# A change to a kernel

A Trainium2 kernel in raw Bass. Each change is traced through the code before it is run; then its result is given, and at the end why.

## The inputs

From the reference program:

~~~python
kernel_name = 'mk_vit_tower_d1_tok_img1024_r4_b50127'
~~~

The reference program's inputs, by name, type and shape:

~~~text
x: float32 [64, 3, 96, 96]
L0_tok_W: float32 [256, 768]
L0_tok_b: float32 [256]
L0_tok_class_token: float32 [1, 1, 256]
L0_tok_pos_embedding: float32 [1, 37, 256]
L0_attn_Wq: float32 [256, 256]
L0_attn_bq: float32 [256]
L0_attn_Wk: float32 [256, 256]
L0_attn_bk: float32 [256]
L0_attn_Wv: float32 [256, 256]
L0_attn_bv: float32 [256]
L0_attn_Wo: float32 [256, 256]
L0_attn_bo: float32 [256]
L0_attn_R: float32 [16, 16]
L0_ffn_rms_w: float32 [256]
L0_ffn_gate_w: float32 [8, 256]
L0_ffn_W1: float32 [8, 256, 1024]
L0_ffn_b1: float32 [8, 1024]
L0_ffn_W2: float32 [8, 1024, 256]
L0_ffn_b2: float32 [8, 256]
~~~

## The kernel

This version passes the check below. Parts that the changes do not touch are left out, as marked.

~~~python
from contextlib import ExitStack
import concourse.bass as bass
from concourse import mybir
F32 = mybir.dt.float32
F32R = mybir.dt.float32r
I32 = mybir.dt.int32
ALU = mybir.AluOpType
ACT = mybir.ActivationFunctionType
AX = mybir.AxisListType
P = 128
IMGS, N = 64, 37
T = IMGS * N
NT = -(-T // P)
D = 256
KD = D // P
PIX = 768
KP = PIX // P
HD = 16
GI = 8
NG = IMGS // GI
GC = GI * N
SL = 64
NE, FF = 8, 1024
KF = FF // P
# ... lines 25 to 40 stand in the diff
    if not isinstance(count, int) or count > 0:
        eng.wait_ge(sem, count)
def settle(eng, sem, count, settled, value):
    eng.wait_ge(settled, value)
    eng.wait_ge(sem, count)
def vit_kernel(nc, xin, w_all, Rm, tok_b, cls_tok, pos, small_d, bo, W1, b1, W2, b2, consts, ids, out):
    with ExitStack() as ctx:
        def at(name, shape, dt, offset):
# ... lines 49 to 51 left out
        arena_bytes = 212832
        base = -(-nc.sbuf_base // 32) * 32
        ctx.enter_context(nc.sbuf_tensor("arena", [P, arena_bytes // 4], F32))
        class Region:
            def __init__(self, start, end):
                self.at, self.end = start, end
            def put(self, name, shape, dt):
                size = 4
                for s in shape[1:]:
                    size *= s
                size = -(-size // 32) * 32
                t = at(name, shape, dt, base + self.at)
                self.at += size
# ... lines 65 to 93 stand in the diff
        iota = cst[:, 4 * P:5 * P]
        valid = cst[:, 5 * P:5 * P + 1]
        id1 = top.put("id1", [P, NT], F32)
        small = top.put("small", [P, (3 + 1 + NE) * KD], F32)
        b_c = small[:, 0:3 * KD].rearrange("p (a k) -> p a k", k=KD)
        rms_c = small[:, 3 * KD:4 * KD]
        gate_sb = small[:, 4 * KD:].rearrange("p (k e) -> p k e", k=KD)
        eps_ln = top.put("eps_ln", [P, 1], F32)
        eps_z = top.put("eps_z", [P, 1], F32)
        mv = top.put("mv", [P, NT, 2], F32)
        std = top.put("std", [P, NT], F32)
        rstd = top.put("rstd", [P, NT], F32)
        mvt = [top.put(f"mvt{p}", [P, 2], F32) for p in range(2)]
        bn = [top.put(f"bn{p}", [P, 6], F32) for p in range(2)]
        gidx = top.put("gidx", [P, NS], I32)
        sidx = top.put("sidx", [P, NS], I32)
        slot_score = top.put("slot_score", [P, NS], F32)
        gi = [top.put(f"gi{p}", [P, 1], I32) for p in range(2)]
# ... lines 112 to 173 stand in the diff
        rows_d = nc.dram_tensor("rows_scratch", [NT * P, 2 * D], F32).ap()
        out_rows = out.rearrange("b n d -> (b n) d")
# ... lines 176 to 197 stand in the diff
            for o in (0, 64):
                sp.dma_start(tab_raw[o:o + N, :], pos[0]).then_inc(S.tab_in, 16)
# ... lines 200 to 214 stand in the diff
            sp.wait_ge(S.rbd_zero, 1)
            for h in range(P // HD):
                sp.dma_start(rbd_raw[h * HD:(h + 1) * HD, h * HD:(h + 1) * HD], Rm).then_inc(S.r_in, 16)
            with sp.Fori(1, NT // 2) as j:
                load_x(2 * j, 0)
                load_x(2 * j + 1, 1)
            load_x(NT - 1, (NT - 1) % 2)
            def load_expert(e, done):
                sp.dma_start(wff[:, e, 0:KD * FF].rearrange("p (k f) -> p k f", k=KD),
# ... lines 224 to 248 stand in the diff
            nc.gpsimd.memset(eps_ln[:], LN_EPS).then_inc(S.zeroed, 1)
            nc.gpsimd.memset(spare[:], 0.0)
            nc.gpsimd.memset(eps_z[:], Z_EPS).then_inc(S.zeroed, 1)
            pool.wait_ge(S.w_in, 16)
            pool.wait_ge(S.w_emb_hi, 1)
# ... lines 254 to 286 stand in the diff
                after(pool, S.row_copied, t - 1)
                after(pool, row_in[p], 16 * (t // 2))
                nc.gpsimd.tensor_copy(gi[p][:], gidx[:, bass.ds(t, 1)]).then_inc(S.gi_ready, 1)
                pool.wait_ge(S.gi_ready, t + 1)
                nc.gpsimd.tensor_tensor(spare[:], spare[:], spare[:], ALU.add)
                nc.gpsimd.indirect_dma_start(
                    row[p][:], None, rows_d, bass.IndirectOffsetOnAxis(ap=gi[p][:, 0:1], axis=0)
                ).then_inc(row_in[p], 16)
            def scatter(t, p):
                settle(pool, S.o_ready, t + 1, S.tables, 1)
                after(pool, o_saved[p], 16 * (t // 2))
                nc.gpsimd.tensor_copy(si[p][:], sidx[:, bass.ds(t, 1)]).then_inc(S.si_ready, 1)
                pool.wait_ge(S.si_ready, t + 1)
                nc.gpsimd.tensor_tensor(spare[:], spare[:], spare[:], ALU.add)
                nc.gpsimd.indirect_dma_start(
                    out_rows, bass.IndirectOffsetOnAxis(ap=si[p][:, 0:1], axis=0), o_sb[p][:], None,
                    bounds_check=T - 1, oob_is_err=False).then_inc(o_saved[p], 16)
            def body4(t, p):
                if inside(t, NS):
                    gather(t, p)
                if inside(t - 3, NS):
                    scatter(t - 3, 1 - p)
            pipeline(pool, NS, 3, body4)
            pool.wait_ge(S.o_saved0, 16 * (NS // 2))
            pool.wait_ge(S.o_saved1, 16 * (NS // 2))
        @block.scalar
# ... lines 313 to 329 stand in the diff
                    nc.scalar.activation(std[:, p:p + 1], mvt[p][:, 1:2], ACT.Sqrt,
                                         bias=eps_ln[:, 0:1]).then_inc(S.std_ready, 1)
                j = i - 3
                if inside(j, NT):
                    act.wait_ge(S.xhat_T, j + 1)
                    nc.scalar.copy(xn_hi[:, :, bass.ds(j * P, P)],
                                   bk(3 - p)[:, 0:D].rearrange("p (k t) -> p k t", k=KD)).then_inc(S.xn_hi_ready, 1)
                if isinstance(i, int) and i == 2:
                    act.wait_ge(S.w_in, 32)
                    nc.scalar.copy(wq_hi[:].rearrange("p a k d -> p (a k d)"), w_raw[:, WEMB:QC]).then_inc(S.w_hi, 1)
                    nc.scalar.copy(wo_hi[:].rearrange("p k d -> p (k d)"), w_raw[:, QC:]).then_inc(S.w_hi, 1)
                    act.wait_ge(S.r_in, 16 * (P // HD))
                    nc.scalar.mul(r_hi[:], rbd_raw[:], 0.25).then_inc(S.w_hi, 1)
            pipeline(act, NT, 3, body)
            def proj(g, mm, pair, hi, hi_ready, sq, sq_ready, bias_row, free):
                act.wait_ge(mm, g + 1)
# ... lines 346 to 354 left out
            def pairs(g, js):
                for j in js:
                    act.wait_ge(S.pair_T, 4 * g + j + 1)
                    after(act, S.kv_mm, 4 * g + j - 1)
                    nc.scalar.copy(kv_t[j % 2][:], bk(6 + j % 2)).then_inc(S.pair_ready, 1)
            def attend(i, p):
# ... lines 361 to 367 left out
                if inside(g, NG):
                    proj(g, S.q_mm, 0, q_hi, S.q_hi_ready, s_q, S.sq_ready, 0, S.fq_mm)
                    proj(g, S.k_mm, 1, k_hi, S.k_hi_ready, s_k, S.sk_ready, 1, S.fk_mm)
                if inside(h, NG):
                    pairs(h, (2, 3))
                if inside(g, NG):
                    act.wait_ge(S.fq_mm, g + 1)
                    after(act, S.o_mm, g - 1)
                    nc.scalar.activation(qp[p][:], bank[0][:, :, 0:GC], ACT.Exp).then_inc(S.qp_ready, 1)
                    act.wait_ge(S.fk_mm, g + 1)
                    after(act, S.kv_mm, 4 * (g - 1))
                    nc.scalar.activation(kp[p][:, :, :, 0:N], bank[1][:, :, 0:GC].rearrange("p m (b t) -> p m b t", b=GI),
# ... lines 380 to 389 stand in the diff
            nc.scalar.activation(std[:], t19[0][:], ACT.Sqrt).then_inc(S.rt_act, 1)
            def scale_gT(i, p):
                act.wait_ge(S.gT_mm, i + 1)
                after(act, S.logits_mm, i - 1)
                for k in range(KD):
                    ins = nc.scalar.mul(gT[p][:, k, :], bk(2 + p)[:, k * P:(k + 1) * P], rms_c[:, k:k + 1])
                ins.then_inc(S.gT_ready, 1)
            pipeline(act, NT, 0, scale_gT)
            act.wait_ge(S.rt, 5)
            nc.scalar.activation(rt2[:], rt1[:], ACT.Exp).then_inc(S.rt_act, 1)
            def body4(t, p):
                if inside(t, NS):
                    act.wait_ge(S.x_T, t + 1)
                    after(act, S.s1_mm, t - 1)
                    for k in range(KD):
                        ins = nc.scalar.mul(xT[p][:, k, :], bk(6)[:, k * P:(k + 1) * P], rms_c[:, k:k + 1])
                    ins.then_inc(S.xT_ready, 1)
                t = t - 2
                if inside(t, NS):
                    act.wait_ge(S.act_T, t + 1)
                    after(act, S.s2_mm, t - 1)
                    nc.scalar.copy(actT[p][:, 0:KF // 2, :].rearrange("p k t -> p (k t)"), bk(4)).then_inc(S.actT_a, 1)
                t, p = t + 1, 1 - p
# ... lines 413 to 419 stand in the diff
            V = nc.vector
            V.memset(tab[:].bitcast(F32), 0.0).then_inc(S.tab_done, 1)
            dve.wait_ge(S.tab_in, 96)
            for o in (0, 64):
                V.tensor_tensor(tab_raw[o:o + N, :], tab_raw[o:o + N, :], tab_add[o:o + N, :],
                                ALU.add).then_inc(S.tab_sum, 1)
            dve.wait_ge(S.tab_sum, 2)
            dve.wait_ge(S.tab_done, 1)
            V.tensor_copy(tab[0:N, :], tab_raw[0:N, :])
            V.tensor_copy(tab_tmp[64:64 + N, :], tab_raw[64:64 + N, :]).then_inc(S.tab_hi, 1)
# ... lines 430 to 449 stand in the diff
                                    ALU.subtract, ALU.mult).then_inc(S.xhat_ready, 1)
                j = i - 3
                if inside(j, NT):
                    dve.wait_ge(S.xn_hi_ready, j + 1)
                    V.tensor_tensor(xn_lo[:, :, bass.ds(j * P, P)],
                                    bk(3 - p)[:, 0:D].rearrange("p (k t) -> p k t", k=KD),
                                    xn_hi[:, :, bass.ds(j * P, P)].bitcast(F32), ALU.subtract).then_inc(S.xn_lo_ready, 1)
                if isinstance(i, int) and i == 2:
                    dve.wait_ge(S.w_hi, 3)
                    V.tensor_tensor(wq_lo[:].rearrange("p a k d -> p (a k d)"), w_raw[:, WEMB:QC],
                                    wq_hi[:].rearrange("p a k d -> p (a k d)").bitcast(F32), ALU.subtract)
                    V.tensor_tensor(wo_lo[:].rearrange("p k d -> p (k d)"), w_raw[:, QC:],
# ... lines 462 to 467 stand in the diff
                dve.wait_ge(other, g + 1)
                after(dve, free, g)
                for m in range(KD):
                    ins = V.scalar_tensor_tensor(lo[:, m, :], bank[pair][:, m, 0:GC], b_c[:, bias_row, m:m + 1],
                                                 hi[:, m, :].bitcast(F32), ALU.add, ALU.subtract)
# ... lines 473 to 481 left out
            def attend(i, p):
                g, h = i, i - 1
                if inside(h, NG):
                    dve.wait_ge(S.s_copied, h + 1)
                    V.reciprocal(s_sb[:], s_sb[:]).then_inc(S.z_ready, 1)
                if inside(g, NG):
# ... lines 488 to 492 left out
                    low_part(g, 0, 0, q_hi, S.q_hi_ready, S.sq_ready, q_lo, S.q_lo_ready, S.fq_mm)
                if inside(h, NG):
                    mask_kv(h, 1 - p, 0)
                if inside(g, NG):
                    low_part(g, 1, 1, k_hi, S.k_hi_ready, S.sk_ready, k_lo, S.k_lo_ready, S.fk_mm)
                if inside(h, NG):
                    mask_kv(h, 1 - p, 1)
                    dve.wait_ge(S.z_ready, h + 1)
                    dve.wait_ge(S.o_mm, h + 1)
# ... lines 502 to 520 stand in the diff
                ins.then_inc(S.batch, 1)
                dve.wait_ge(S.batch, steps[0])
            dve.wait_ge(S.rt_act, 1)
            step(V.reciprocal(rstd[:], std[:]))
            step(V.tensor_tensor(t19[1][:], rstd[:], rstd[:], ALU.mult))
            V.tensor_tensor(t19[0][:], t19[1][:], mv[:, :, 1], ALU.mult).then_inc(S.rt_pe, 1)
            dve.wait_ge(S.rt_pe, 1)
            step(V.tensor_scalar(t19[0][:], t19[0][:], RMS_EPS, None, ALU.add))
            dve.wait_ge(S.rt_act, 2)
# ... lines 530 to 542 stand in the diff
                return x[:, :, None].broadcast_to([P, NE, NT])
            tiles_last = "p e i -> p i e"
            count = [0]
            def rstep(ins):
# ... lines 547 to 552 stand in the diff
            rstep(V.tensor_tensor(onehot[:], logit[:], it(mx), ALU.is_equal))
            prio = iota[:, NE:0:-1]
            rstep(V.tensor_tensor(onehot[:], onehot[:], ex(prio), ALU.mult))
            rstep(V.tensor_tensor(rt1[:], logit[:], it(mx), ALU.subtract))
            rstep(V.tensor_reduce(t19[0][:], onehot[:].rearrange(tiles_last), AX.X, ALU.max))
            rstep(V.tensor_tensor(onehot[:], it(t19[0]), ex(prio), ALU.is_equal))
            rstep(V.tensor_scalar(onehot[:, :, NT - 1], onehot[:, :, NT - 1], valid, None, ALU.mult))
            dve.wait_ge(S.rt_act, 3)
            rstep(V.tensor_reduce(t19[1][:], rt2[:].rearrange(tiles_last), AX.X, ALU.add))
            rstep(V.reciprocal(t19[1][:], t19[1][:]))
# ... lines 563 to 593 left out
            def hot(i, p):
                after(dve, S.hot_mm, i - 1)
                V.tensor_scalar(sp_hot[p][:], iota, t19[5][:, bass.ds(i, 1)], None, ALU.is_equal).then_inc(S.hot_ready, 1)
# ... lines 597 to 608 left out
            V.tensor_tensor(slot_score[:], bk(7)[:, 2 * NS:3 * NS], t26[2][:], ALU.add).then_inc(S.tables, 1)
            def body4(i, p):
                t = i - 2
                if inside(t, NS):
                    dve.wait_ge(S.act_T, t + 1)
                    after(dve, S.s2_mm, t - 1)
                    V.tensor_copy(actT[p][:, KF // 2:, :].rearrange("p k t -> p (k t)"), bk(5)).then_inc(S.actT_b, 1)
                t, r = i - 1, 1 - p
                if inside(t, NS):
# ... lines 618 to 620 left out
                    V.tensor_tensor(act_f[r][:].rearrange("p (a f) -> p a f", a=2), bank[r][:],
                                    b1_bc[:, bass.ds(e, 1), :].rearrange("p a (b f) -> p (a b) f", b=2),
                                    ALU.add).then_inc(S.pre_act, 1)
                t = i - 2
                if inside(t, NS):
                    e = dve.value_load(e_tile[0:1, bass.ds(t, 1)], min_val=0, max_val=NE - 1)
                    dve.wait_ge(S.s2_mm, t + 1)
                    V.tensor_tensor(y_sb[:], bk(7)[:, 0:D], b2_bc[:, bass.ds(e, 1), :].rearrange("p a d -> p (a d)"),
                                    ALU.add).then_inc(S.y_ready, 1)
                    dve.wait_ge(S.y_ready, t + 1)
                    after(dve, o_saved[p], 16 * (t // 2))
                    V.scalar_tensor_tensor(o_sb[p][:], y_sb[:], slot_score[:, bass.ds(t, 1)], h2c[p][:],
                                           ALU.mult, ALU.add).then_inc(S.o_ready, 1)
                if inside(i, NS):
                    dve.wait_ge(row_in[p], 16 * (i // 2 + 1))
                    after(dve, S.o_ready, i - 1)
                    V.tensor_copy(h2c[p][:], row[p][:, D:]).then_inc(S.row_copied, 1)
            dve.wait_ge(S.bias_in, 32)
            pipeline(dve, NS, 2, body4)
        @block.tensor
        def _(pe):
            def mm(o, lhsT, rhs, first, last):
                return nc.tensor.matmul(o, lhsT, rhs, start=first, stop=last, skip_group_check=True)
            def mm3(o, w, x, first, last):
                mm(o, w[1], x[0], first, False)
                mm(o, w[0], x[1], False, False)
                return mm(o, w[0], x[0], False, last)
            pe.wait_ge(S.w_emb_split, 1)
# ... lines 649 to 661 stand in the diff
                    after(pe, S.xn_lo_ready, j - 1)
                    for k in range(KD):
                        ins = nc.tensor.transpose(bk(2 + p)[:, k * P:(k + 1) * P], xhat[p][:, k * P:(k + 1) * P], ident)
                    ins.then_inc(S.xhat_T, 1)
            pipeline(pe, NT, 2, stage1)
            def project(g, which, pair):
                for m in range(KD):
                    for k in range(KD):
                        ins = mm3(bank[pair][:, m, 0:GC],
                                  (wq_hi[:, which, k, m * P:(m + 1) * P], wq_lo[:, which, k, m * P:(m + 1) * P]),
# ... lines 672 to 701 left out
            def attend(i, p):
# ... lines 703 to 729 left out
                if inside(g, NG):
                    pe.wait_ge(S.q_lo_ready, g + 1)
                    feature(g, 0, q_hi, q_lo, s_q).then_inc(S.fq_mm, 1)
# ... lines 733 to 735 left out
                if inside(g, NG):
                    pe.wait_ge(S.k_lo_ready, g + 1)
                    feature(g, 1, k_hi, k_lo, s_k).then_inc(S.fk_mm, 1)
                if inside(h, NG):
                    pe.wait_ge(S.kv_ready, 2 * h + 2)
                    for b in range(GI):
                        for m in range(KD):
                            c = (b // 2 % 2) * 2 * P + m * P
                            ins = mm(bk(4 + m)[:, b * N:(b + 1) * N], kv_sb[:, b // 4, b % 2, c:c + P],
                                     qp[ph][:, m, b * N:(b + 1) * N], True, True)
                    ins.then_inc(S.o_mm, 1)
            pe.wait_ge(S.w_split, 1)
            pe.wait_ge(S.blk_done, 1)
# ... lines 749 to 776 stand in the diff
            pe.wait_ge(S.payload_ready, 3)
            def table(i, p):
                pe.wait_ge(S.hot_ready, i + 1)
                first = isinstance(i, int) and i == 0
                last = isinstance(i, int) and i == NT - 1
                mm(bk(7)[:, 0:3 * NS], sp_hot[p][:], payload[:, bass.ds(i, 1), :, :].rearrange("p a c s -> p (a c s)"),
                   first, last).then_inc(S.hot_mm, 1)
            pipeline(pe, NT, 0, table)
# ... lines 785 to 792 left out
            def body4(i, p):
# ... lines 794 to 815 left out
                if inside(t, NS):
                    e = pe.value_load(e_tile[0:1, bass.ds(t, 1)], min_val=0, max_val=NE - 1)
                    after(pe, S.o_ready, t)
                    pe.wait_ge(S.actT_a, t + 1)
                    for k in range(KF):
                        if k == KF // 2:
# ... lines 822 to 830 stand in the diff
    import concourse.bacc as bacc
    from concourse.bass_utils import run_bass_kernel_spmd
# ... lines 833 to 852 left out
        np.eye(P, dtype=f), (head[:, None] == head[None, :]).astype(f),
        (np.arange(P)[:, None] < np.arange(P)[None, :]).astype(f), np.ones((P, P), f),
        np.tile(np.arange(P, dtype=f), (P, 1)),
# ... lines 856 to 875 left out
~~~

## The check

Each version is built for the chip and then run in the instruction-level simulator with its race detector on. The run must end, and the outputs must be finite and agree with the reference within bounds. A version can fail by a data race, a semaphore race, a deadlock, NaN or inf, wrong values, a read of memory that it has not written, or a refusal by the build. The simulator fills memory that was never written with NaN and refuses most reads of bytes that still belong to an earlier tile.

## Change 1, to the kernel above

~~~diff
--- before.py
+++ after.py
@@ -25,16 +25,16 @@
 NS = (T + NE * (P - 1)) // P
 LN_EPS, RMS_EPS, Z_EPS = 1e-5, 1e-6, 1e-8
 KB = 1024
-def pipeline(eng, n, skew, body, first=None):
-    lo = first or (skew + 3) // 2 * 2
-    hi = n // 2 * 2
+def pipeline(eng, n, skew, body, first=None, by=2):
+    lo = first or (skew + 1 + by) // by * by
+    hi = n // by * by
     for i in range(lo):
-        body(i, i % 2)
-    with eng.Fori(lo // 2, hi // 2) as j:
-        body(2 * j, 0)
-        body(2 * j + 1, 1)
+        body(i, i % by)
+    with eng.Fori(lo // by, hi // by) as j:
+        for u in range(by):
+            body(by * j + u, u)
     for i in range(hi, n + skew):
-        body(i, i % 2)
+        body(i, i % by)
 def inside(i, n):
     return not isinstance(i, int) or 0 <= i < n
 def after(eng, sem, count):
@@ -65,29 +65,33 @@
                 assert self.at <= self.end, (name, self.at, self.end)
                 return t
         EB = 4 * (KD * FF + KF * D)
-        half = NE // 2 * EB
         wff = at("wff", [P, NE, KD * FF + KF * D], F32, base)
-        low, mid, top = Region(0, half), Region(half, 2 * half), Region(2 * half, arena_bytes)
         WEMB = KP * D
         WQKV = 3 * KD * D
-        w_raw = low.put("w_raw", [P, WEMB + WQKV + KD * D], F32)
+        top0 = NE * EB
+        low = Region(0, 2 * EB)
         wemb_hi = low.put("wemb_hi", [P, KP, D], F32R)
         wemb_lo = low.put("wemb_lo", [P, KP, D], F32R)
         x_raw = [low.put(f"x_raw{p}", [P, KP + 1, P], F32) for p in range(2)]
         x_hi = [low.put(f"x_hi{p}", [P, KP + 1, P], F32R) for p in range(2)]
-        x_lo = [low.put(f"x_lo{p}", [P, KP, P], F32R) for p in range(2)]
         xhat = [low.put(f"xhat{p}", [P, D], F32) for p in range(2)]
-        tab_raw = low.put("tab_raw", [P, D], F32)
-        tab_add = low.put("tab_add", [P, D], F32)
-        tab = low.put("tab", [P, D], F32R)
-        tab_tmp = low.put("tab_tmp", [P, D], F32R)
+        mid = Region(2 * EB, 6 * EB)
         xn_hi = mid.put("xn_hi", [P, KD, NT * P], F32R)
         xn_lo = mid.put("xn_lo", [P, KD, NT * P], F32R)
-        wq_hi = mid.put("wq_hi", [P, 3, KD, D], F32R)
-        wq_lo = mid.put("wq_lo", [P, 3, KD, D], F32R)
-        s_q = mid.put("s_q", [P, KD, GC], F32)
-        s_k = mid.put("s_k", [P, KD, GC], F32)
         kv_t = [mid.put(f"kv_t{r}", [P, 4 * P], F32) for r in range(2)]
+        vt = [mid.put(f"vt{p}", [P, KD, GI, SL], F32) for p in range(2)]
+        s_sb = mid.put("s_sb", [P, KD, GC], F32)
+        late1 = Region(6 * EB, top0)
+        w_raw = late1.put("w_raw", [P, WEMB + WQKV + KD * D], F32)
+        x_lo = [late1.put(f"x_lo{p}", [P, KP, P], F32R) for p in range(2)]
+        tab_raw = late1.put("tab_raw", [P, D], F32)
+        tab_add = late1.put("tab_add", [P, D], F32)
+        tab = late1.put("tab", [P, D], F32R)
+        tab_tmp = late1.put("tab_tmp", [P, D], F32R)
+        late2 = Region(6 * EB, top0)
+        outT = late2.put("outT", [P, KD, NT * P], F32)
+        kv_sb = late2.put("kv_sb", [P, 2, 2, 4 * P], F32)
+        top = Region(top0, arena_bytes)
         cst = top.put("cst", [P, 5 * P + 2], F32)
         ident, mask = cst[:, 0:P], cst[:, P:2 * P]
         upper, ones = cst[:, 2 * P:3 * P], cst[:, 3 * P:4 * P]
@@ -112,62 +116,72 @@
         si = [top.put(f"si{p}", [P, 1], I32) for p in range(2)]
         spare = top.put("spare", [P, 1], F32)
         e_tile = top.put("e_tile", [P, NS], I32)
-        ffn_start = top.at
+        t19_0 = top.put("t19_0", [P, NT], F32)
+        t19_1 = top.put("t19_1", [P, NT], F32)
+        t19_2 = top.put("t19_2", [P, NT], F32)
+        h_start = top.at
         h_tok = top.put("h_tok", [P, NT, D], F32)
-        outT = top.put("outT", [P, KD, NT * P], F32)
-        wo_hi = top.put("wo_hi", [P, KD, D], F32R)
-        wo_lo = top.put("wo_lo", [P, KD, D], F32R)
-        bo_bc = top.put("bo_bc", [P, D], F32)
-        ph2_start = top.at
-        blk = top.put("blk", [P, P], F32)
-        rbd_raw = top.put("rbd_raw", [P, P], F32)
-        r_hi = top.put("r_hi", [P, P], F32R)
-        r_lo = top.put("r_lo", [P, P], F32R)
-        q_hi = top.put("q_hi", [P, KD, GC], F32R)
-        q_lo = top.put("q_lo", [P, KD, GC], F32R)
-        k_hi = top.put("k_hi", [P, KD, GC], F32R)
-        k_lo = top.put("k_lo", [P, KD, GC], F32R)
-        qp = [top.put(f"qp{p}", [P, KD, GC], F32) for p in range(2)]
-        kp = [top.put(f"kp{p}", [P, KD, GI, SL], F32) for p in range(2)]
-        low2 = Region(low.at, half)
-        vt = [low2.put(f"vt{p}", [P, KD, GI, SL], F32) for p in range(2)]
-        s_sb = low2.put("s_sb", [P, KD, GC], F32)
-        kv_sb = Region(0, 14 * KB).put("kv_sb", [P, 2, 2, 4 * P], F32)
-        top3 = Region(ph2_start, arena_bytes)
-        oh = [top3.put(f"oh{p}", [P, KD, P], F32R) for p in range(2)]
-        ol = [top3.put(f"ol{p}", [P, KD, P], F32R) for p in range(2)]
-        h2_t = [top3.put(f"h2_t{p}", [P, D], F32) for p in range(2)]
-        g_tok = [top3.put(f"g_tok{p}", [P, D], F32) for p in range(2)]
-        gT = [top3.put(f"gT{p}", [P, KD, P], F32) for p in range(2)]
+        bias_start = top.at
+        b1_bc = top.put("b1_bc", [P, NE, FF], F32)
+        b2_bc = top.put("b2_bc", [P, NE, D], F32)
+        work_start = top.at
+        ph2 = Region(bias_start, work_start)
+        wq_hi = ph2.put("wq_hi", [P, 3, KD, D], F32R)
+        wq_lo = ph2.put("wq_lo", [P, 3, KD, D], F32R)
+        blk = ph2.put("blk", [P, P], F32)
+        r_hi = ph2.put("r_hi", [P, P], F32R)
+        r_lo = ph2.put("r_lo", [P, P], F32R)
+        q_hi = ph2.put("q_hi", [P, KD, GC], F32R)
+        q_lo = ph2.put("q_lo", [P, KD, GC], F32R)
+        k_hi = ph2.put("k_hi", [P, KD, GC], F32R)
+        k_lo = ph2.put("k_lo", [P, KD, GC], F32R)
+        kp = [ph2.put(f"kp{p}", [P, KD, GI, SL], F32) for p in range(2)]
+        s_q = ph2.put("s_q", [P, KD, GC], F32)
+        work = Region(work_start, arena_bytes)
+        wo_hi = work.put("wo_hi", [P, KD, D], F32R)
+        wo_lo = work.put("wo_lo", [P, KD, D], F32R)
+        bo_split = work.put("bo_split", [P, D], F32R)
+        ones_r = work.put("ones_r", [P, P], F32R)
+        work2 = Region(work.at, arena_bytes)
+        rbd_raw = work2.put("rbd_raw", [P, P], F32)
+        bo_raw = work2.put("bo_raw", [P, D], F32)
+        bo_tmp = work2.put("bo_tmp", [P, D], F32R)
+        qp = [work2.put("qp0", [P, KD, GC], F32), mid.put("qp1", [P, KD, GC], F32)]
+        s_k = work2.put("s_k", [P, KD, GC], F32)
+        work3 = Region(work.at, arena_bytes)
+        oh = [work3.put(f"oh{p}", [P, KD, P], F32R) for p in range(4)]
+        ol = [work3.put(f"ol{p}", [P, KD, P], F32R) for p in range(4)]
+        work3b = Region(work.at, arena_bytes)
+        g_tok = [work3b.put(f"g_tok{p}", [P, D], F32) for p in range(4)]
+        gT = [work3b.put(f"gT{p}", [P, KD, P], F32) for p in range(2)]
         R = NE * NT
-        logit = top3.put("logit", [P, NE, NT], F32)
-        onehot = top3.put("onehot", [P, NE, NT], F32)
-        rt1 = top3.put("rt1", [P, NE, NT], F32)
-        rt2 = top3.put("rt2", [P, NE, NT], F32)
-        tot = top3.put("tot", [P, NE, NT], F32)
-        mx = top3.put("mx", [P, NT], F32)
-        t19 = [top3.put(f"t19_{i}", [P, NT], F32) for i in range(6)]
-        slot_i = top3.put("slot_i", [P, NT], I32)
-        st_i = top3.put("st_i", [P, NT], I32)
-        sp_i = top3.put("sp_i", [P, NT], I32)
-        t8 = [top3.put(f"t8_{i}", [P, NE], F32) for i in range(6)]
-        t8i = top3.put("t8i", [P, NE], I32)
-        t26 = [top3.put(f"t26_{i}", [P, NS], F32) for i in range(3)]
-        cmp26 = top3.put("cmp26", [P, NS, NE], F32)
-        st_hot = top3.put("st_hot", [P, NT, NS], F32)
-        sc_hi = top3.put("sc_hi", [P, NT], F32R)
-        payload = top3.put("payload", [P, NT, 3, NS], F32R)
-        sp_hot = [top3.put(f"sp_hot{p}", [P, P], F32R) for p in range(2)]
-        top4 = Region(ffn_start, arena_bytes)
-        b1_bc = top4.put("b1_bc", [P, NE, FF], F32)
-        b2_bc = top4.put("b2_bc", [P, NE, D], F32)
-        row = [top4.put(f"row{p}", [P, 2 * D], F32) for p in range(2)]
-        h2c = [top4.put(f"h2c{p}", [P, D], F32) for p in range(2)]
-        xT = [top4.put(f"xT{p}", [P, KD, P], F32) for p in range(2)]
-        act_f = [top4.put(f"act_f{p}", [P, FF], F32) for p in range(2)]
-        actT = [top4.put(f"actT{p}", [P, KF, P], F32) for p in range(2)]
-        y_sb = top4.put("y_sb", [P, D], F32)
-        o_sb = [top4.put(f"o_sb{p}", [P, D], F32) for p in range(2)]
+        rr = Region(h_start, bias_start)
+        logit = rr.put("logit", [P, NE, NT], F32)
+        onehot = rr.put("onehot", [P, NE, NT], F32)
+        rt1 = rr.put("rt1", [P, NE, NT], F32)
+        rt2 = rr.put("rt2", [P, NE, NT], F32)
+        tot = rr.put("tot", [P, NE, NT], F32)
+        mx = rr.put("mx", [P, NT], F32)
+        t19 = [t19_0, t19_1, t19_2] + [rr.put(f"t19_{i}", [P, NT], F32) for i in range(3, 6)]
+        slot_i = rr.put("slot_i", [P, NT], I32)
+        st_i = rr.put("st_i", [P, NT], I32)
+        sp_i = rr.put("sp_i", [P, NT], I32)
+        t8 = [rr.put(f"t8_{i}", [P, NE], F32) for i in range(6)]
+        t8i = rr.put("t8i", [P, NE], I32)
+        t26 = [rr.put(f"t26_{i}", [P, NS], F32) for i in range(3)]
+        cmp26 = rr.put("cmp26", [P, NS, NE], F32)
+        st_hot = rr.put("st_hot", [P, NT, NS], F32)
+        sc_hi = rr.put("sc_hi", [P, NT], F32R)
+        payload = rr.put("payload", [P, NT, 3, NS], F32R)
+        sp_hot = [rr.put(f"sp_hot{p}", [P, P], F32R) for p in range(2)]
+        ffn_a, ffn_b = Region(h_start, bias_start), Region(work_start, arena_bytes)
+        act_f = [ffn_a.put(f"act_f{p}", [P, FF], F32) for p in range(2)]
+        actT = [ffn_a.put(f"actT{p}", [P, KF, P], F32) for p in range(2)]
+        h2c = [ffn_a.put(f"h2c{p}", [P, D], F32) for p in range(2)]
+        y_sb = ffn_a.put("y_sb", [P, D], F32)
+        row = [ffn_b.put(f"row{p}", [P, 2 * D], F32) for p in range(2)]
+        xT = [ffn_b.put(f"xT{p}", [P, KD, P], F32) for p in range(2)]
+        o_sb = [ffn_b.put(f"o_sb{p}", [P, D], F32) for p in range(2)]
         bank = [ctx.enter_context(nc.psum_tensor(f"bank{i}", [P, 2, 512], F32)) for i in range(4)]
         def bk(i):
             return bank[i // 2][:, i % 2, :]
@@ -176,22 +190,24 @@
         s = {}
         for name in (
             "w_in tab_in cst_in zeroed w_emb_hi w_emb_split w_hi w_split tab_sum tab_hi tab_lo tab_done blk_done rbd_zero r_in "
-            "x_in0 x_in1 x_hi_ready x_lo_ready emb_mm h_ready bn_done var_ready std_ready rstd_ready xhat_ready "
-            "xhat_T xn_hi_ready xn_lo_ready bo_added "
+            "x_in0 x_in1 x_hi_ready x_lo_ready emb_half emb_mm h_ready bn_done var_ready std_ready rstd_ready xhat_ready "
+            "xhat_T xn_hi_ready xn_lo_ready tail_zero bo_hi bo_ready "
             "v_mm q_mm k_mm v_ready q_hi_ready q_lo_ready sq_ready k_hi_ready k_lo_ready sk_ready fq_mm fk_mm "
             "qp_ready kp_ready pair_T pair_ready kv_mm kv_ready z_ready s_mm o_mm s_copied out_ready "
-            "oh_ready ol_ready wo_mm h2_ready h2_bn h2_mv h2_kept mv_ready batch g_ready g_saved0 g_saved1 h2_saved gT_mm gT_ready logits_mm "
+            "oh_ready ol_ready wo_mm h2_bn h2_mv h2_kept mv_ready batch g_ready g_saved0 g_saved1 g_saved2 g_saved3 h2_saved gT_mm gT_ready logits_mm "
             "rt rt_act rt_pe hot_ready hot_mm payload_ready table_mm tables "
-            "wff_low wff_high bias_in "
+            "wff_in bias_in "
             "gi_ready si_ready row_in0 row_in1 row_copied x_T xT_ready s1_mm pre_act act_ready act_T actT_a actT_b s2_mm y_ready o_ready "
             "o_saved0 o_saved1"
         ).split():
             s[name] = sem(name)
         S = type("S", (), s)
-        x_in, g_saved = [S.x_in0, S.x_in1], [S.g_saved0, S.g_saved1]
+        x_in, g_saved = [S.x_in0, S.x_in1], [S.g_saved0, S.g_saved1, S.g_saved2, S.g_saved3]
         row_in, o_saved = [S.row_in0, S.row_in1], [S.o_saved0, S.o_saved1]
         block = ctx.enter_context(nc.Block())
         QC = WEMB + WQKV
+        CST = 16 * 5
+        HB = KP // 2
         @block.sync
         def _(sp):
             sp.dma_start(w_raw[:, 0:WEMB], w_all[:, 0:WEMB]).then_inc(S.w_in, 16)
@@ -200,15 +216,15 @@
                 sp.dma_start(tab_add[o:o + 1, :], cls_tok[0]).then_inc(S.tab_in, 16)
                 sp.dma_start(tab_add[o + 1:o + N, :], tok_b[None, :].broadcast_to([N - 1, D])).then_inc(S.tab_in, 16)
             def load_x(i, p):
-                after(sp, S.x_hi_ready, i - 1)
-                after(sp, S.x_lo_ready, i - 1)
+                after(sp, S.x_lo_ready, 2 * (i - 1))
                 sp.dma_start(x_raw[p][:], xin[bass.ds(i, 1)].rearrange("a p k t -> (a p) k t")
                              if not isinstance(i, int) else xin[i]).then_inc(x_in[p], 16)
             load_x(0, 0)
             sp.dma_start(cst[:], consts).then_inc(S.cst_in, 16)
             sp.dma_start(id1[:], ids).then_inc(S.cst_in, 16)
             sp.dma_start(small[:], small_d).then_inc(S.cst_in, 16)
-            sp.dma_start(bo_bc[:], bo[None, :].broadcast_to([P, D])).then_inc(S.cst_in, 16)
+            for o in (0, 64):
+                sp.dma_start(bo_raw[o:o + 1, :], bo[None, :]).then_inc(S.cst_in, 16)
             load_x(1, 1)
             sp.wait_ge(S.w_in, 16)
             sp.dma_start(w_raw[:, WEMB:], w_all[:, WEMB:]).then_inc(S.w_in, 16)
@@ -224,25 +240,20 @@
                              W1[e].rearrange("(k p) f -> p k f", p=P)).then_inc(done, 16)
                 sp.dma_start(wff[:, e, KD * FF:].rearrange("p (k d) -> p k d", k=KF),
                              W2[e].rearrange("(k p) d -> p k d", p=P)).then_inc(done, 16)
+            sp.wait_ge(S.xn_lo_ready, NT)
+            load_expert(0, S.wff_in)
+            load_expert(1, S.wff_in)
             sp.wait_ge(S.out_ready, NG)
-            for e in range(NE):
-                load_expert(e, S.wff_low if e < NE // 2 else S.wff_high)
-            sp.wait_ge(S.h2_kept, NT)
-            sp.dma_start(rows_d[:, D:].rearrange("(i p) d -> p i d", p=P), h_tok[:]).then_inc(S.h2_saved, 16)
-            def save_g(i, p):
-                after(sp, S.g_ready, i + 1)
-                sp.dma_start(rows_d[bass.ds(i * P, P), 0:D], g_tok[p][:]).then_inc(g_saved[p], 16)
-            pipeline(sp, NT, 0, save_g)
-            sp.wait_ge(S.h2_saved, 16)
-            sp.wait_ge(S.g_saved0, 16 * ((NT + 1) // 2))
-            sp.wait_ge(S.g_saved1, 16 * (NT // 2))
-            sp.wait_ge(S.tables, 1)
+            for e in range(2, 6):
+                load_expert(e, S.wff_in)
             sp.dma_start(b1_bc[:], b1[None].broadcast_to([P, NE, FF])).then_inc(S.bias_in, 16)
             sp.dma_start(b2_bc[:], b2[None].broadcast_to([P, NE, D])).then_inc(S.bias_in, 16)
+            sp.wait_ge(S.ol_ready, NT)
+            load_expert(6, S.wff_in)
+            load_expert(7, S.wff_in)
         @block.gpsimd
         def _(pool):
             nc.gpsimd.memset(rbd_raw[:], 0.0).then_inc(S.rbd_zero, 1)
-            nc.gpsimd.memset(outT[:, :, T:], 0.0).then_inc(S.zeroed, 1)
             for p in range(2):
                 nc.gpsimd.memset(kp[p][:, :, :, N:], 0.0).then_inc(S.zeroed, 1)
                 nc.gpsimd.memset(vt[p][:, :, :, N:], 0.0).then_inc(S.zeroed, 1)
@@ -254,33 +265,33 @@
             nc.gpsimd.tensor_tensor(wemb_lo[:].rearrange("p k d -> p (k d)"), w_raw[:, 0:WEMB],
                                     wemb_hi[:].rearrange("p k d -> p (k d)").bitcast(F32),
                                     ALU.subtract).then_inc(S.w_emb_split, 1)
-            pool.wait_ge(S.cst_in, 64)
+            pool.wait_ge(S.cst_in, CST)
             def body(i, p):
-                if inside(i, NT):
-                    settle(pool, S.x_hi_ready, i + 1, S.cst_in, 64)
-                    after(pool, S.emb_mm, i - 1)
-                    nc.gpsimd.tensor_tensor(x_lo[p][:], x_raw[p][:, 0:KP, :], x_hi[p][:, 0:KP, :].bitcast(F32),
+                for h in range(2):
+                    settle(pool, S.x_hi_ready, 2 * i + h + 1, S.cst_in, CST)
+                    after(pool, S.emb_mm if h else S.emb_half, i - 1)
+                    ks = slice(h * HB, h * HB + HB)
+                    nc.gpsimd.tensor_tensor(x_lo[p][:, ks, :], x_raw[p][:, ks, :], x_hi[p][:, ks, :].bitcast(F32),
                                             ALU.subtract).then_inc(S.x_lo_ready, 1)
-                j = i - 3
-                if inside(j, NT):
-                    settle(pool, S.xhat_ready, j + 1, S.cst_in, 64)
-                    hj = h_tok[:, bass.ds(j, 1), :].rearrange("p a d -> p (a d)")
-                    nc.gpsimd.tensor_tensor(hj, hj, bo_bc[:], ALU.add).then_inc(S.bo_added, 1)
-            pipeline(pool, NT, 3, body)
+            pipeline(pool, NT, 0, body)
+            pool.wait_ge(S.xn_lo_ready, NT)
+            nc.gpsimd.memset(outT[:, :, T:], 0.0).then_inc(S.tail_zero, 1)
             def low_out(i, p):
-                if inside(i, NT):
-                    settle(pool, S.oh_ready, i + 1, S.cst_in, 64)
-                    after(pool, S.wo_mm, i - 1)
-                    nc.gpsimd.tensor_tensor(ol[p][:], outT[:, :, bass.ds(i * P, P)], oh[p][:].bitcast(F32),
-                                            ALU.subtract).then_inc(S.ol_ready, 1)
-                j = i - 2
-                if inside(j, NT):
-                    settle(pool, S.h2_ready, j + 1, S.cst_in, 64)
-                    nc.gpsimd.tensor_copy(h_tok[:, bass.ds(j, 1), :].rearrange("p a d -> p (a d)"),
-                                          h2_t[p][:]).then_inc(S.h2_kept, 1)
-            pipeline(pool, NT, 2, low_out)
+                settle(pool, S.oh_ready, i + 1, S.cst_in, CST)
+                after(pool, S.wo_mm, i - 3)
+                nc.gpsimd.tensor_tensor(ol[p][:], outT[:, :, bass.ds(i * P, P)], oh[p][:].bitcast(F32),
+                                        ALU.subtract).then_inc(S.ol_ready, 1)
+            pipeline(pool, NT, 0, low_out, by=4)
+            pool.wait_ge(S.h2_kept, NT)
+            pool.dma_start(rows_d[:, D:].rearrange("(i p) d -> p i d", p=P), h_tok[:]).then_inc(S.h2_saved, 16)
+            def save_g(i, p):
+                pool.wait_ge(S.g_ready, i + 1)
+                pool.dma_start(rows_d[bass.ds(i * P, P), 0:D], g_tok[p][:]).then_inc(g_saved[p], 16)
+            pipeline(pool, NT, 0, save_g, by=4)
             pool.wait_ge(S.tables, 1)
-            pool.wait_ge(S.bias_in, 32)
+            pool.wait_ge(S.h2_saved, 16)
+            for p in range(4):
+                pool.wait_ge(g_saved[p], 16 * len(range(p, NT, 4)))
             def gather(t, p):
                 pool.wait_ge(S.tables, 1)
                 after(pool, S.x_T, t - 1)
@@ -313,17 +324,14 @@
         def _(act):
             act.wait_ge(S.w_in, 16)
             nc.scalar.copy(wemb_hi[:].rearrange("p k d -> p (k d)"), w_raw[:, 0:WEMB]).then_inc(S.w_emb_hi, 1)
-            act.wait_ge(S.zeroed, 7)
+            act.wait_ge(S.zeroed, 6)
             def body(i, p):
                 if inside(i, NT):
                     act.wait_ge(x_in[p], 16 * (i // 2 + 1))
-                    after(act, S.emb_mm, i - 1)
-                    nc.scalar.copy(x_hi[p][:], x_raw[p][:]).then_inc(S.x_hi_ready, 1)
-                j = i - 1
-                if inside(j, NT):
-                    act.wait_ge(S.emb_mm, j + 1)
-                    nc.scalar.copy(h_tok[:, bass.ds(j, 1), :].rearrange("p a d -> p (a d)"),
-                                   bk(1 - p)[:, 0:D]).then_inc(S.h_ready, 1)
+                    for h in range(2):
+                        after(act, S.emb_mm if h else S.emb_half, i - 1)
+                        ks = slice(HB, KP + 1) if h else slice(0, HB)
+                        nc.scalar.copy(x_hi[p][:, ks, :], x_raw[p][:, ks, :]).then_inc(S.x_hi_ready, 1)
                 j = i - 2
                 if inside(j, NT):
                     act.wait_ge(S.var_ready, j + 1)
@@ -380,10 +388,17 @@
                                          ACT.Exp).then_inc(S.kp_ready, 1)
             pipeline(act, NG, 1, attend, 2)
             def high_out(i, p):
-                after(act, S.wo_mm, i - 1)
-                nc.scalar.copy(oh[p][:], outT[:, :, bass.ds(i * P, P)]).then_inc(S.oh_ready, 1)
+                if inside(i, NT):
+                    after(act, S.wo_mm, i - 3)
+                    nc.scalar.copy(oh[p][:], outT[:, :, bass.ds(i * P, P)]).then_inc(S.oh_ready, 1)
+                j = i - 2
+                if inside(j, NT):
+                    act.wait_ge(S.h2_bn, j + 1)
+                    nc.scalar.copy(h_tok[:, bass.ds(j, 1), :].rearrange("p a d -> p (a d)"),
+                                   bk((p + 2) % 4)[:, 0:D]).then_inc(S.h2_kept, 1)
             act.wait_ge(S.out_ready, NG)
-            pipeline(act, NT, 0, high_out)
+            act.wait_ge(S.tail_zero, 1)
+            pipeline(act, NT, 2, high_out, 4, 4)
             act.wait_ge(S.mv_ready, NT)
             nc.scalar.activation(std[:], mv[:, :, 1], ACT.Sqrt, bias=eps_ln[:, 0:1]).then_inc(S.rt_act, 1)
             act.wait_ge(S.batch, 3)
@@ -413,7 +428,7 @@
                 if inside(t, NS):
                     act.wait_ge(S.pre_act, t + 1)
                     nc.scalar.activation(act_f[p][:], act_f[p][:], ACT.Silu).then_inc(S.act_ready, 1)
-            act.wait_ge(S.bias_in, 32)
+            act.wait_ge(S.tables, 1)
             pipeline(act, NS, 2, body4)
         @block.vector
         def _(dve):
@@ -430,20 +445,23 @@
             dve.wait_ge(S.tab_hi, 1)
             V.tensor_tensor(tab[64:64 + N, :], tab_raw[64:64 + N, :], tab_tmp[64:64 + N, :].bitcast(F32),
                             ALU.subtract).then_inc(S.tab_done, 1)
-            dve.wait_ge(S.cst_in, 64)
+            dve.wait_ge(S.cst_in, CST)
             V.tensor_scalar(blk[:], mask, -0.5 / HD, None, ALU.mult).then_inc(S.blk_done, 1)
             def body(i, p):
                 j = i - 1
                 if inside(j, NT):
-                    dve.wait_ge(S.h_ready, j + 1)
+                    dve.wait_ge(S.emb_mm, j + 1)
+                    V.tensor_copy(h_tok[:, bass.ds(j, 1), :].rearrange("p a d -> p (a d)"),
+                                  bk(1 - p)[:, 0:D]).then_inc(S.h_ready, 1)
                     V.bn_stats(bn[1 - p][:], bk(1 - p)[:, 0:D]).then_inc(S.bn_done, 1)
-                    settle(dve, S.bn_done, j + 1, S.cst_in, 64)
+                    settle(dve, S.bn_done, j + 1, S.cst_in, CST)
                     V.bn_aggr(mvt[1 - p][:], bn[1 - p][:]).then_inc(S.var_ready, 1)
                 j = i - 2
                 if inside(j, NT):
                     dve.wait_ge(S.std_ready, j + 1)
                     V.reciprocal(rstd[:, p:p + 1], std[:, p:p + 1]).then_inc(S.rstd_ready, 1)
                     dve.wait_ge(S.rstd_ready, j + 1)
+                    dve.wait_ge(S.h_ready, j + 1)
                     after(dve, S.xhat_T, j - 1)
                     V.tensor_scalar(xhat[p][:], h_tok[:, bass.ds(j, 1), :].rearrange("p a d -> p (a d)"),
                                     mvt[p][:, 0:1], rstd[:, p:p + 1],
@@ -462,6 +480,14 @@
                                     wo_hi[:].rearrange("p k d -> p (k d)").bitcast(F32), ALU.subtract)
                     V.scalar_tensor_tensor(r_lo[:], rbd_raw[:], 0.25, r_hi[:].bitcast(F32), ALU.mult,
                                            ALU.subtract).then_inc(S.w_split, 1)
+                    V.tensor_copy(ones_r[:], ones)
+                    V.memset(bo_split[:].bitcast(F32), 0.0).then_inc(S.bo_hi, 1)
+                    dve.wait_ge(S.bo_hi, 1)
+                    V.tensor_copy(bo_split[0:1, :], bo_raw[0:1, :])
+                    V.tensor_copy(bo_tmp[64:65, :], bo_raw[64:65, :]).then_inc(S.bo_hi, 1)
+                    dve.wait_ge(S.bo_hi, 2)
+                    V.tensor_tensor(bo_split[64:65, :], bo_raw[64:65, :], bo_tmp[64:65, :].bitcast(F32),
+                                    ALU.subtract).then_inc(S.bo_ready, 1)
             pipeline(dve, NT, 3, body)
             def low_part(g, pair, bias_row, hi, hi_ready, other, lo, lo_ready, free):
                 dve.wait_ge(hi_ready, g + 1)
@@ -502,19 +528,14 @@
                     V.tensor_tensor(outT[:, :, bass.ds(h * GC, GC)], bank[2][:, :, 0:GC], s_sb[:],
                                     ALU.mult).then_inc(S.out_ready, 1)
             pipeline(dve, NG, 1, attend, 2)
-            def resid(i, p):
+            def stats(i, p):
                 dve.wait_ge(S.wo_mm, i + 1)
-                dve.wait_ge(S.bo_added, i + 1)
-                hi_ = h_tok[:, bass.ds(i, 1), :].rearrange("p a d -> p (a d)")
-                after(dve, S.h2_kept, i - 1)
-                V.tensor_tensor(h2_t[p][:], bk(p)[:, 0:D], hi_, ALU.add).then_inc(S.h2_ready, 1)
-                dve.wait_ge(S.h2_ready, i + 1)
-                V.bn_stats(bn[p][:], h2_t[p][:]).then_inc(S.h2_bn, 1)
-                settle(dve, S.h2_bn, i + 1, S.cst_in, 64)
-                V.bn_aggr(mvt[p][:], bn[p][:]).then_inc(S.h2_mv, 1)
+                V.bn_stats(bn[p % 2][:], bk(p)[:, 0:D]).then_inc(S.h2_bn, 1)
+                settle(dve, S.h2_bn, i + 1, S.cst_in, CST)
+                V.bn_aggr(mvt[p % 2][:], bn[p % 2][:]).then_inc(S.h2_mv, 1)
                 dve.wait_ge(S.h2_mv, i + 1)
-                V.tensor_copy(mv[:, bass.ds(i, 1), :].rearrange("p a s -> p (a s)"), mvt[p][:]).then_inc(S.mv_ready, 1)
-            pipeline(dve, NT, 0, resid)
+                V.tensor_copy(mv[:, bass.ds(i, 1), :].rearrange("p a s -> p (a s)"), mvt[p % 2][:]).then_inc(S.mv_ready, 1)
+            pipeline(dve, NT, 0, stats, by=4)
             steps = [0]
             def step(ins, name=None):
                 steps[0] += 1
@@ -530,13 +551,13 @@
             step(V.reciprocal(t19[2][:], std[:]))
             step(V.tensor_tensor(rstd[:], rstd[:], t19[2][:], ALU.mult))
             def norm2(i, p):
-                after(dve, S.gT_mm, i - 1)
-                after(dve, g_saved[p], 16 * (i // 2))
+                after(dve, S.gT_mm, i - 3)
+                after(dve, g_saved[p], 16 * (i // 4))
                 V.tensor_scalar(g_tok[p][:], h_tok[:, bass.ds(i, 1), :].rearrange("p a d -> p (a d)"),
                                 mv[:, bass.ds(i, 1), 0], rstd[:, bass.ds(i, 1)],
                                 ALU.subtract, ALU.mult).then_inc(S.g_ready, 1)
             dve.wait_ge(S.h2_kept, NT)
-            pipeline(dve, NT, 0, norm2)
+            pipeline(dve, NT, 0, norm2, by=4)
             def it(x):
                 return x[:, None, :].broadcast_to([P, NE, NT])
             def ex(x):
@@ -547,6 +568,7 @@
                 count[0] += 1
                 ins.then_inc(S.rt, 1)
                 dve.wait_ge(S.rt, count[0])
+            dve.wait_ge(S.h2_saved, 16)
             dve.wait_ge(S.logits_mm, NT)
             rstep(V.tensor_copy(logit[:].rearrange(tiles_last), bk(4)[:, 0:R].rearrange("p (i e) -> p i e", e=NE)))
             rstep(V.tensor_reduce(mx[:], logit[:].rearrange(tiles_last), AX.X, ALU.max))
@@ -649,13 +671,16 @@
             pe.wait_ge(S.tab_done, 2)
             def stage1(i, p):
                 if inside(i, NT):
-                    pe.wait_ge(S.x_lo_ready, i + 1)
+                    after(pe, S.h_ready, i - 1)
                     after(pe, S.bn_done, i - 1)
-                    mm(bk(p)[:, 0:D], x_hi[p][:, KP, :], tab[:], True, False)
                     for k in range(KP):
+                        if k % HB == 0:
+                            pe.wait_ge(S.x_lo_ready, 2 * i + k // HB + 1)
                         ins = mm3(bk(p)[:, 0:D], (x_hi[p][:, k, :], x_lo[p][:, k, :]),
-                                  (wemb_hi[:, k, :], wemb_lo[:, k, :]), False, k == KP - 1)
-                    ins.then_inc(S.emb_mm, 1)
+                                  (wemb_hi[:, k, :], wemb_lo[:, k, :]), k == 0, False)
+                        if k == HB - 1:
+                            ins.then_inc(S.emb_half, 1)
+                    mm(bk(p)[:, 0:D], x_hi[p][:, KP, :], tab[:], False, True).then_inc(S.emb_mm, 1)
                 j = i - 2
                 if inside(j, NT):
                     pe.wait_ge(S.xhat_ready, j + 1)
@@ -749,28 +774,32 @@
             pe.wait_ge(S.xn_lo_ready, NT)
             pipeline(pe, NG, 1, attend, 2)
             def wo(i, p):
+                after(pe, S.h2_kept, i - 3)
+                o = bk(p)[:, 0:D]
+                mm(o, ident, h_tok[:, bass.ds(i, 1), :].rearrange("p a d -> p (a d)"), True, False)
+                mm(o, ones_r[:], bo_split[:], False, False)
                 pe.wait_ge(S.ol_ready, i + 1)
-                after(pe, S.h2_ready, i - 1)
                 for m in range(KD):
-                    ins = mm3(bk(p)[:, 0:D], (oh[p][:, m, :], ol[p][:, m, :]), (wo_hi[:, m, :], wo_lo[:, m, :]),
-                              m == 0, m == KD - 1)
+                    ins = mm3(o, (oh[p][:, m, :], ol[p][:, m, :]), (wo_hi[:, m, :], wo_lo[:, m, :]),
+                              False, m == KD - 1)
                 ins.then_inc(S.wo_mm, 1)
-            pipeline(pe, NT, 0, wo)
+            pe.wait_ge(S.bo_ready, 1)
+            pipeline(pe, NT, 0, wo, by=4)
             def gate_tile(i, p):
                 if inside(i, NT):
                     pe.wait_ge(S.g_ready, i + 1)
                     after(pe, S.gT_ready, i - 1)
                     for k in range(KD):
-                        ins = nc.tensor.transpose(bk(2 + p)[:, k * P:(k + 1) * P], g_tok[p][:, k * P:(k + 1) * P], ident)
+                        ins = nc.tensor.transpose(bk(2 + p % 2)[:, k * P:(k + 1) * P], g_tok[p][:, k * P:(k + 1) * P], ident)
                     ins.then_inc(S.gT_mm, 1)
                 j = i - 1
                 if inside(j, NT):
                     pe.wait_ge(S.gT_ready, j + 1)
                     for k in range(KD):
-                        ins = mm(bk(4)[:, bass.ds(j * NE, NE)], gT[1 - p][:, k, :], gate_sb[:, k, :], k == 0, k == KD - 1)
+                        ins = mm(bk(4)[:, bass.ds(j * NE, NE)], gT[(p + 1) % 2][:, k, :], gate_sb[:, k, :], k == 0, k == KD - 1)
                     ins.then_inc(S.logits_mm, 1)
             pe.wait_ge(S.out_ready, NG)
-            pipeline(pe, NT, 1, gate_tile)
+            pipeline(pe, NT, 1, gate_tile, by=4)
             pe.wait_ge(S.rt, 8)
             mm(bk(5)[:, 0:R], upper, onehot[:].rearrange("p e i -> p (e i)"), True, True)
             mm(bk(6)[:, 0:R], ones, onehot[:].rearrange("p e i -> p (e i)"), True, True).then_inc(S.rt_pe, 1)
@@ -822,9 +851,8 @@
                             pe.wait_ge(S.actT_b, t + 1)
                         ins = mm(bk(7)[:, 0:D], actT[p][:, k, :], weights(e, KD * FF + k * D, D), k == 0, k == KF - 1)
                     ins.then_inc(S.s2_mm, 1)
-            pe.wait_ge(S.bias_in, 32)
-            pe.wait_ge(S.wff_low, 16 * NE)
-            pe.wait_ge(S.wff_high, 16 * NE)
+            pe.wait_ge(S.tables, 1)
+            pe.wait_ge(S.wff_in, 16 * 2 * NE)
             pipeline(pe, NS, 2, body4)
 def kernel(**inputs):
     import numpy as np
~~~

### Trace

1. Hunks in order.
- `pipeline` gains `by`.
- The arena is carved anew: `low`, `mid`, `late1`, `late2`, `top`, `ph2`, `work*`, `rr`, `ffn_a`, `ffn_b`.
- Semaphores: `emb_half`, `tail_zero`, `bo_hi`, `bo_ready`, `g_saved2/3`, `wff_in` come; `bo_added`, `h2_ready`, `wff_low/high` go.
- SP: `load_x` waits on `x_lo_ready`; `bo_raw` rows 0 and 64; expert and bias loads move earlier.
- Pool: half-tile `x_lo`, `outT` tail memset, `low_out` over 4 buffers, row saves.
- ACT: half-tile `x_hi`, `h2_kept` copies. DVE: `h_tok` copy, `bo_split`, `stats`, `norm2` over 4.
- PE: split stage 1, residual and bias inside `wo`, `gate_tile` over 4, new FFN waits.

2. Space. EB is 16384, so `top0` = 131072. `low`: 12288 + 7168 + 7168 + 2048 = 28672 of 32768. `mid`: 38912 + 4096 + 8192 + 2368 + `qp1` 2368 = 55936 of 65536. `late1`: 14336 + 6144 + 4096 = 24576; `late2`: 19456 + 8192 = 27648; both within 32768. `top` constants come to 4288, so `h_start` = 135360, `bias_start` = 154816, `work_start` = 195776, leaving 17056. `ph2` is 33856 of 40960. `work` 5632 plus the largest sub-region 8192 = 13824. `rr` is 14208 of 19456. `ffn_a`: 8192 + 8192 + 2048 + 1024 = 19456, exactly full, and the assert is `<=`. It fits.

3. `pipeline` with `by=4`, n = 19. Skew 0 gives lo = 4, hi = 16, Fori 1..3, tail 16..18. `gate_tile` skew 1 gives lo 4, tail 16..19. `high_out` has first 4, tail 16..20. At the first loop trip `i-3` is 1 or more, so no register wait is negative.

4. Stage 1 halves. Can `x_hi` be overwritten early? Half 0 of tile i waits `emb_half >= i-1`, so PE has finished k 0..2 of tile i-2; half 1, including row KP, waits `emb_mm`, now on the last matmul, which reads that row. Pool's `x_lo` has the same waits. For tile 2 the values are 1 and 1. PE waits `2*i + k // HB + 1`: for tile 18, 37 then 38, the total of 2*19. `load_x(i)` waits `2*(i-1)`, meaning both halves of tile i-2 are split. `start` is at k = 0 and stop at the `tab` matmul.

5. Banks in stage 1. DVE copies `h_tok`, then runs `bn_stats` from `bk(1 - p)`; PE waits both `h_ready` and `bn_done` at i-1 before reusing the bank. The normalisation has `dve.wait_ge(S.h_ready, j + 1)`, a same-engine wait that covers its read. ACT no longer reads these banks.

6. Counts. Removing the early `outT` memset leaves 2 `kp`, 2 `vt`, 2 eps = 6, matching `zeroed, 6`. CST = 80 = cst, id1, small and two bo rows. `wff_in` is 8 × 2 × 16 = 256, as PE waits.

7. `bo_split`. Are all 128 rows written? The memset covers all and `bo_hi` 1 is awaited; rows 0 and 64 follow, with `bo_hi` 2 between `bo_tmp` and its read. `bo_raw` is read only in the two rows loaded. PE waits `bo_ready`. Ones times hi plus lo gives the bias on every token; operand types agree within each matmul.

8. Does the `outT` tail memset hit live bytes? It touches 9472..9728 and 19200..19456 of the region: `w_raw` and `x_lo[1]`. It waits `xn_lo_ready >= 19`; DVE's weight split came earlier on that queue, after `w_hi` 3, and the last xn tile follows every `emb_mm`. ACT waits `tail_zero` before `high_out`, and Pool's read follows `oh_ready`. Closed. `kv_sb` covers dead `x_lo` and `tab` bytes by the same chain.

9. `wo` now writes `bk(0)` before `ol_ready`. Can ACT or DVE still be in bank 0 or 1 for group 7? The lines placing the normaliser's bank are left out. But PE's last `o_mm` waits `kv_ready, 2 * h + 2`, produced by DVE after `dve.wait_ge(S.s_copied, h + 1)`, so that copy is finished wherever it lives. Feature reads feed `qp` and `kp`, needed by those same products, and the `q_lo`/`k_lo` subtractions precede their feature matmuls. Closed.

10. `wo` rotation. PE at i waits `h2_kept >= i-3`, so tile i-4 is copied out, after its `h2_bn`; ACT and DVE therefore never share a bank, which the Trainium skill counts as a collision even for two reads. ACT's `bk((p + 2) % 4)` is tile i-2. `oh` and `ol` reuse waits `wo_mm >= i-3`. ACT overwrites `h_tok` j only after `wo_mm` j+1, past PE's residual read. No cycle: ACT at i needs `wo_mm` i-1, which needs `oh` i-2, already issued.

11. `bn` has two buffers; `h2_mv` is awaited before the next but one write. `t19_0..2`, used while `h_tok` lives, are in `top`.

12. Early weight loads. Experts 0-1 cover `low` after `xn_lo_ready` 19: x, wemb and xhat are consumed. Experts 2-5 and biases cover `mid` and `ph2` after `out_ready` 8: xn, kp, vt, q, k and s are consumed. Experts 6-7 cover `outT` after `ol_ready` 19, each preceded by ACT's `oh` read. Only DVE reads the biases, after `bias_in` 32.

13. Row saves. The Pool queue may issue plain DMAs by the Trainium skill. `g_saved[p]` totals are 5, 5, 5, 4; DVE waits `16 * (i // 4)` and `gT_mm >= i-3`. Pool waits `h2_saved` and all four totals before any gather, so `rows_d` is complete. `gT[(p + 1) % 2]` is (i-1) % 2, matching ACT.

14. `rr` over `h_tok`: `dve.wait_ge(S.h2_saved, 16)` stands before the first `logit` write, and so does `dve.wait_ge(S.logits_mm, NT)`, which covers the reads of `norm2`, since PE waits `g_ready` in `gate_tile`. `g_tok` lies over `oh`, written after `h2_kept` 19, hence after all `wo_mm`. FFN buffers over `payload` and `sp_hot` are written after `tables`, which follows the table matmuls; `xT` and `o_sb` over `g_tok` follow the gathers and thus the saves.

15. The riskiest new access is the early PE write to `bk(0)`, closed by `kv_ready` following `s_copied`. The next is `rr` on `h_tok`, closed by the `h2_saved` and `logits_mm` waits. No fault was found; the forecast is a pass, the remaining doubt lying in the lines left out.

Verdict before the run: it passes the check (chance of passing: 83 in 100).

### Result

The version passed the check.

## Why change 1 passed

A near version failed with a data race:

~~~text
PsumBankConflict: PSUM bank conflict (core 0): Activation READ(bank0) and the earlier DVE READ(bank0) both use PSUM bank 0, partitions 0-31, and nothing orders them: the earlier instruction is DVE instruction #226 and engine Activation is only synchronized with DVE instructions through #225.
Prior Instruction I-1542 : DVE BNStats wait:S[wo_mm]>=1 out=[dt.float32@bn0_84_set:[[6, 128], [1, 6]]] in=[dt.float32@bank0_set:[[1024, 128], [1, 256]]]  update:S[h2_bn]++1
Current Instruction I-986 : ACT TensorCopy wait:S[wo_mm]>=1 out=[dt.float32@h_tok_98_set:[[4864, 128], [1, 256]]] in=[dt.float32@bank0_set:[[1024, 128], [1, 256]]]  update:S[h2_kept]++1
~~~

From that version to this one:

~~~diff
--- before.py
+++ after.py
@@ -394,7 +394,7 @@
                 j = i - 2
                 if inside(j, NT):
-                    act.wait_ge(S.wo_mm, j + 1)
+                    act.wait_ge(S.h2_bn, j + 1)
                     nc.scalar.copy(h_tok[:, bass.ds(j, 1), :].rearrange("p a d -> p (a d)"),
-                                   bk(p % 2)[:, 0:D]).then_inc(S.h2_kept, 1)
+                                   bk((p + 2) % 4)[:, 0:D]).then_inc(S.h2_kept, 1)
             act.wait_ge(S.out_ready, NG)
             act.wait_ge(S.tail_zero, 1)
@@ -531,10 +531,10 @@
             def stats(i, p):
                 dve.wait_ge(S.wo_mm, i + 1)
-                V.bn_stats(bn[p][:], bk(p)[:, 0:D]).then_inc(S.h2_bn, 1)
+                V.bn_stats(bn[p % 2][:], bk(p)[:, 0:D]).then_inc(S.h2_bn, 1)
                 settle(dve, S.h2_bn, i + 1, S.cst_in, CST)
-                V.bn_aggr(mvt[p][:], bn[p][:]).then_inc(S.h2_mv, 1)
+                V.bn_aggr(mvt[p % 2][:], bn[p % 2][:]).then_inc(S.h2_mv, 1)
                 dve.wait_ge(S.h2_mv, i + 1)
-                V.tensor_copy(mv[:, bass.ds(i, 1), :].rearrange("p a s -> p (a s)"), mvt[p][:]).then_inc(S.mv_ready, 1)
-            pipeline(dve, NT, 0, stats)
+                V.tensor_copy(mv[:, bass.ds(i, 1), :].rearrange("p a s -> p (a s)"), mvt[p % 2][:]).then_inc(S.mv_ready, 1)
+            pipeline(dve, NT, 0, stats, by=4)
             steps = [0]
             def step(ins, name=None):
@@ -775,7 +775,6 @@
             pipeline(pe, NG, 1, attend, 2)
             def wo(i, p):
-                after(pe, S.h2_kept, i - 1)
-                after(pe, S.h2_bn, i - 1)
-                o = bk(p % 2)[:, 0:D]
+                after(pe, S.h2_kept, i - 3)
+                o = bk(p)[:, 0:D]
                 mm(o, ident, h_tok[:, bass.ds(i, 1), :].rearrange("p a d -> p (a d)"), True, False)
                 mm(o, ones_r[:], bo_split[:], False, False)
~~~

The weakest place is the tail of the output projection: the bank `wo` fills for a tile is read by two engines, DVE in `V.bn_stats(bn[p % 2][:], bk(p)[:, 0:D])` and ACT in the copy into `h_tok`. The Trainium skill's PSUM page counts two engines reading one bank and quadrant at once as a collision, and the message applies the same rule.

In the near version both readers woke on the same event. The message names the pair: DVE BNStats and ACT TensorCopy, each with `wait:S[wo_mm]>=1`, both on bank 0, with nothing ordering ACT after DVE instruction #226. Here ACT has `act.wait_ge(S.h2_bn, j + 1)`, and `h2_bn` is incremented by that very `bn_stats`, so the copy starts after the DVE read. The wait still implies `wo_mm`, so PE's residual read of `h_tok` is also past.

PE's reuse then needs one wait. `after(pe, S.h2_kept, i - 3)` covers tile i-4, and `h2_kept` follows `h2_bn`, so the dropped `h2_bn` wait on PE is implied. The four-bank rotation agrees: ACT at i handles tile i-2 and uses `bk((p + 2) % 4)`, the bank that `stats` and `wo` call `bk(p)` for that tile.

On a chip. No chip run of this version is shown, and a pass in the simulator leaves that open.

The trace in hindsight. The forecast was right. Step 10 decided it: it has tile i-4 copied out "after its `h2_bn`" and concludes that ACT and DVE never share a bank, treating two reads as a collision. That is exactly the pair in the near version's message. Step 15 ranked another access as riskiest, PE's early write to `bk(0)`.

Step 10, which decided it, is not false. Step 1 is too broad where it says the expert loads move earlier: only experts 0 and 1 do, 2 to 5 keep the `out_ready` wait, and 6 and 7 now wait longer, for `ol_ready`, as step 12 has it. The byte totals, loop bounds and semaphore counts recount as written. Step 9 leans on left-out lines for the normaliser's bank, though it argues from the printed `s_copied` and `kv_ready` waits; the pass settles that doubt for the simulator.

To carry over. When a change lets a second engine read a PSUM bank, check that its wait follows the first reader and not only the matmul that filled the bank, since two reads of one bank and quadrant collide too. Then check that the wait guarding the bank's reuse follows both readers.
